# A change to a kernel

A Trainium2 kernel in raw Bass. Each change is traced through the code before it is run; then its result is given, and at the end why.

## The inputs

The reference program's inputs, by name, type and shape:

~~~text
x: float32 [2, 1024, 512]
ctx_1024: float32 [2, 2048, 512]
mask_Bx1xSxS2_ik1: int32 [2, 1, 1024, 2048]
L0_attn_wq: float32 [512, 512]
L0_attn_bq: float32 [512]
L0_attn_wk: float32 [128, 512]
L0_attn_bk: float32 [128]
L0_attn_wv: float32 [128, 512]
L0_attn_bv: float32 [128]
L0_attn_wo: float32 [512, 512]
L0_attn_bo: float32 [512]
L0_xattn_Wq: float32 [512, 512]
L0_xattn_bq: float32 [512]
L0_xattn_Wk: float32 [512, 512]
L0_xattn_bk: float32 [512]
L0_xattn_Wv: float32 [512, 512]
L0_xattn_bv: float32 [512]
L0_xattn_Wo: float32 [512, 512]
L0_xattn_bo: float32 [512]
L0_ffn_router_w: float32 [512, 8]
L0_ffn_router_b: float32 [8]
L0_ffn_expert_w: float32 [8, 512, 512]
L0_ffn_expert_b: float32 [8, 512]
~~~

## The kernel

This version passes the check below. Parts that the changes do not touch are left out, as marked.

~~~python
from contextlib import ExitStack
import concourse.bass as bass
from concourse import mybir
F32 = mybir.dt.float32
F32R = mybir.dt.float32r
BF16 = mybir.dt.bfloat16
I32 = mybir.dt.int32
U32 = mybir.dt.uint32
ALU = mybir.AluOpType
ACT = mybir.ActivationFunctionType
AX = mybir.AxisListType
RMAX = bass.bass_isa.ReduceOp.max
ds = bass.ds
P = 128
B, S, D = 2, 1024, 512
SK = 2048
T = B * S
H, HKV, DH = 16, 4, 32
KC = D // P
GK = 256
NG = SK // GK
E = 8
XT = T // P + E - 1
R = 3 * DH
EPS = 1e-5
SCALE = float(DH) ** -0.5
MASKED = -float(2 ** 100)
# ... lines 28 to 33 stand in the diff
BANK_A = 5
BANK_T = 7
def decoder_layer(nc, x, xT, ctxT, mask, wqT, bq, wkT, bk, wvT, bv, woT, bo,
                  xwqT, xbq, xwkT, xbk, xwvT, xbv, xwoT, xbo, rw, rb, ew, eb, out):
    with ExitStack() as ctx:
        def sb(name, shape, dt=F32):
            return ctx.enter_context(nc.sbuf_tensor(name, shape, dt))
        def sem(name):
            return ctx.enter_context(nc.semaphore(name))
        def dram(name, shape, dt=F32):
            return nc.dram_tensor(name, shape, dt, kind="Internal").ap()
        ps = ctx.enter_context(nc.psum_tensor("ps", [P, 8, 512], F32))
# ... lines 46 to 48 left out
        xk_sc = dram("xk_sc", (B * NG * H * R, GK))
        xv_sc = dram("xv_sc", (B * NG * H * P, 2 * DH))
        mask_sc = dram("mask_sc", (T, SK), BF16)
        att_sc = [dram(f"att_sc{a}", (B * H * P, 512)) for a in range(2)]
        rec_sc = [dram(f"rec_sc{a}", (B * H * 2, 512)) for a in range(2)]
        xs_sc, ys_sc = dram("xs_sc", (XT * P, D)), dram("ys_sc", (XT * P, D))
        x_sc = [dram(f"x_sc{a}", (T, D)) for a in range(2)]
        xw = sb("xw", [P, 5 * KC * D + KC * T])
        W = [xw[:, n * KC * D:(n + 1) * KC * D].rearrange("p (k n) -> p k n", k=KC) for n in range(5)]
        xt = xw[:, 5 * KC * D:].rearrange("p (k t) -> p k t", k=KC)
        bq_s, bk_s = sb("bq_s", [P, KC]), sb("bk_s", [P, 1])
        bv_s = sb("bv_s", [P, P])
        xbq_s, xbk_s = sb("xbq_s", [P, KC]), sb("xbk_s", [P, KC])
        xbv_s = sb("xbv_s", [P, D])
        bo_s = [sb(f"bo_s{a}", [P, D]) for a in range(2)]
        rw_s, rb_s, eb_s = sb("rw_s", [P, KC, E]), sb("rb_s", [P, E]), sb("eb_s", [E, D])
        ident = sb("ident", [P, P])
        neg_ident = sb("neg_ident", [P, P], BF16)
        iota8 = sb("iota8", [P, E])
# ... lines 68 to 73 stand in the diff
        mask0 = sb("mask0", [P, QT, GK], BF16)
        probs = sb("probs", [P, 2, S])
        hi = sb("hi", [P, 2, 512], F32R)
        lo = sb("lo", [P, 2, 512], F32R)
        m_part = sb("m_part", [P, QT, 2])
        m_rest = sb("m_rest", [P, QT])
        m_slot = sb("m_slot", [P, QT])
        m_fin = sb("m_fin", [P, 2, QT])
        m_row = sb("m_row", [QT, P], F32R)
        o_stage = sb("o_stage", [P, 2, 512])
        big = sb("big", [P, 10240])
# ... lines 85 to 104 stand in the diff
        tbl = sb("tbl", [1, 4], I32)
        st = sb("st", [P, 4, 6])
# ... lines 107 to 117 left out
        before = sb("before", [P, NT + 1, E])
# ... lines 119 to 125 left out
        tile_i = sb("tile_i", [1, XT], I32)
        steps = sb("steps", [P, NT])
        iotaT = sb("iotaT", [1, XT])
        earlier = sb("earlier", [P, P])
        ones = sb("ones", [P, P])
        zeros = sb("zeros", [P, D])
# ... lines 132 to 145 stand in the diff
        HEADJOBS = [j for j, (_, kind) in enumerate(JOBS) if kind != "v"]
        @block.sync
        def _(sp):
            sp.dma_start(W[1][:, :, 0:P], wkT.rearrange("(k p) n -> p k n", p=P)).then_inc(s["w_self"], 16)
# ... lines 150 to 166 stand in the diff
                    sp.dma_start(rows[c], src.bitcast(F32)).then_inc(done, 16)
            hj = vj = 0
            for j, (t, kind) in enumerate(JOBS):
                b, c0 = t // 2, (t % 2) * 512
                sp.wait_ge(s["pj_done"], j + 1)
                if kind == "v":
                    for i in range(4):
                        sp.dma_start(v_sc[b * HKV * P:(b + 1) * HKV * P, ((t % 2) * 4 + i) * DH:((t % 2) * 4 + i + 1) * DH]
# ... lines 175 to 177 left out
                    vj += 1
                else:
# ... lines 180 to 185 stand in the diff
            def load_head(pre, buf, qrow, krow, vrow, q, k, v, nk):
                sp.dma_start(qst[0:R, buf, :].bitcast(F32), q[ds(qrow, R), :]).then_inc(s[f"{pre}_stk{buf}"], 16)
                sp.dma_start(kst[0:R, buf, 0:nk].bitcast(F32), k[ds(krow, R), :]).then_inc(s[f"{pre}_stk{buf}"], 16)
                sp.dma_start(vst[:, buf, 0:nk // P, 0:DH], v[ds(vrow, P), 0:(nk // P) * DH]
                             .rearrange("p (c d) -> p c d", d=DH)).then_inc(s[f"{pre}_stk{buf}"], 16)
            def row_of_maxima(pre, buf, n):
                sp.wait_ge(s[f"{pre}_arow"], n + 2)
                sp.dma_start(qst[96:97, buf, :].rearrange("o (t c) -> o t c", t=QT).bitcast(F32),
# ... lines 194 to 199 stand in the diff
            def self_units(j, last=False):
                for g in range(4):
                    if not (last and g > 0):
                        sp.wait_ge(s["s_unit"], 4 * j + g + 1)
                        sp.sem_inc(s["passed"], 1)
# ... lines 205 to 225 stand in the diff
                    sp.dma_start(x_sc[a][t * 256:(t + 1) * 256, :].rearrange("(i p) n -> p i n", p=P), xnew[t % 2])\
                      .then_inc(s[f"o_yst{t % 2}"], 16)
                for t in range(8):
                    b, f, cols = t // 4, t // 2 % 2, slice(t % 2 * 256, t % 2 * 256 + 256)
                    if t >= 2:
                        sp.wait_ge(s["o_mm"], NT * a + 2 * t - 2)
# ... lines 232 to 236 left out
                    if t >= 2:
                        sp.wait_ge(s["o_add"], NT * a + 2 * t - 2)
# ... lines 239 to 241 left out
                        store(t - 3)
                for t in range(5, 8):
# ... lines 244 to 251 stand in the diff
                sp.wait_ge(s["pj_done"], len(JOBS) + j + 1)
                store_parts(xq_sc, (t // 2) * H + m * 4, slice((t % 2) * 512, (t % 2) * 512 + 512), hi[:, j % 2, :], lo[:, j % 2, :],
# ... lines 254 to 281 stand in the diff
            def rest_loads(b, n, h):
                r = rest[b]
                with sp.If(dense[b]):
                    with sp.Fori(1, NG) as slot:
                        sp.wait_ge(r["free"], n + slot)
                        sp.sem_inc(s["passed"], 1)
# ... lines 288 to 310 left out
                            sp.sem_inc(s["passed"], 1)
# ... lines 312 to 346 left out
        def _(pool):
# ... lines 348 to 364 left out
            nc.gpsimd.iota(steps[:, :], pattern=[[P, NT]], base=0, channel_multiplier=0,
                           allow_small_or_imprecise_dtypes=True).then_inc(s["consts"], 1)
            nc.gpsimd.iota(iotaT[:, :], pattern=[[1, XT]], base=0, channel_multiplier=0,
                           allow_small_or_imprecise_dtypes=True).then_inc(s["consts"], 1)
            nc.gpsimd.memset(ones[:, :], 1.0).then_inc(s["consts"], 1)
            nc.gpsimd.memset(zeros[:, :], 0.0).then_inc(s["consts"], 1)
# ... lines 371 to 391 stand in the diff
                pool.wait_ge(s[f"{pre}_acc"], u + 2)
                pool.sem_inc(s["passed"], 1)
# ... lines 394 to 400 stand in the diff
                for t in range(8):
                    pool.wait_ge(s[f"o_x{t % 2}"], 64 * a + 16 * (t // 2) + 16)
                    for i in range(2):
                        nc.gpsimd.tensor_tensor(xres[t % 2][:, i, :], xres[t % 2][:, i, :], bo_s[a][:, :], ALU.add).then_inc(s["o_xb"], 1)
            pool.wait_ge(s["bias"], 16 * 11)
# ... lines 406 to 429 left out
        def _(act):
            for pre in "sc":
                act.sem_inc(s[f"{pre}_exp"], 2)
# ... lines 433 to 439 stand in the diff
                if n >= 2:
                    act.wait_ge(s[f"pj_st{n % 2}"], 48 * (n // 2))
                bias = bk_s[:, 0:1] if kind == "k" else bq_s[:, kind:kind + 1]
                nc.scalar.activation(hi[:, n % 2, :], ps[:, j % 8, :], ACT.Identity, bias=bias).then_inc(s["pj_hi"], 1)
            def copy_maxima(pre, n):
                act.wait_ge(s[f"{pre}_at"], n + 3)
                act.wait_ge(s[f"{pre}_mrow"], 16 * n + 16)
                nc.scalar.activation(m_row[:, :], ps[0:QT, BANK_T, 0:P], ACT.Copy).then_inc(s[f"{pre}_arow"], 1)
            def exps(pre, n, c):
                act.wait_ge(s[f"{pre}_score"], n + 1)
                act.wait_ge(s[f"{pre}_pv"], n + 1)
                nc.scalar.activation(probs[:, c % 2, :].rearrange("p (a b) -> p a b", a=2),
                                     ps[:, BANK_S + 2 * (c % 2):BANK_S + 2 * (c % 2) + 2, :],
                                     ACT.Exp, scale=SCALE).then_inc(s[f"{pre}_exp"], 1)
            def unit_result(pre, u, par):
                act.wait_ge(s[f"{pre}_unit"], u + 2)
# ... lines 456 to 473 stand in the diff
                        act.wait_ge(s["o_tr"], n + 1)
                        nc.scalar.activation(xt[:, :, n % NT * P:(n % NT + 1) * P],
                                             ps[:, 4 + n % 4, :].rearrange("p (k t) -> p k t", k=KC), ACT.Copy).then_inc(s["o_xt"], 1)
                for t in range(8):
                    act.wait_ge(s["o_var"], 16 * a + 2 * t + 2)
                    nc.scalar.activation(sd[:, t % 2 * 2:t % 2 * 2 + 2, 0], mv[:, t % 2 * 2:t % 2 * 2 + 2, 1], ACT.Sqrt,
                                         bias=eps_s[:, 0:1]).then_inc(s["o_sd"], 1)
# ... lines 481 to 484 left out
            for j in range(16):
                act.wait_ge(s["pj_mm"], len(JOBS) + j + 1)
                if j >= 2:
                    act.wait_ge(s[f"pj_st{j % 2}"], 48 * (10 + j // 2))
                nc.scalar.activation(hi[:, j % 2, :], ps[:, j % 8, :], ACT.Identity, bias=xbq_s[:, j % 4:j % 4 + 1]).then_inc(s["pj_hi"], 1)
            act.wait_ge(s["tbl_ok"], 1)
# ... lines 491 to 503 stand in the diff
                        context_slot(kv[b], n)
            for b in range(B):
                copy_maxima("c", 16 * b)
                def cross_units(j, last=False):
# ... lines 508 to 517 stand in the diff
                            with act.Fori(0, NG - 1) as sl:
# ... lines 519 to 524 left out
                            act.sem_inc(s["passed"], 1)
# ... lines 526 to 545 left out
        def _(pe):
# ... lines 547 to 553 left out
            mm = nc.tensor.matmul
# ... lines 555 to 586 left out
            def transpose_maxima(pre, n, par):
                pe.wait_ge(s[f"{pre}_afin"], n + 2)
                pe.wait_ge(s[f"{pre}_arow"], n + 1)
                nc.tensor.transpose(ps[0:QT, BANK_T, 0:P], m_fin[:, par, :], ident[:, :]).then_inc(s[f"{pre}_at"], 1)
            def self_max(n, buf, i):
                for half in range(2):
                    pe.wait_ge(s["s_amax"], 16 * n + 2 * i + half + 1)
                    mm(ps[:, BANK_A + half, :], qst[0:96, buf, i * P:(i + 1) * P],
                       kst[0:96, buf, half * 512:half * 512 + 512], start=True, stop=True).then_inc(s["s_amm"], 1)
# ... lines 596 to 602 left out
            def self_units(j, last=False):
                for g in range(4):
                    u = 4 * j + g
                    ahead = not (last and g >= 2)
                    buf2 = (g + 2) % 4
                    pe.wait_ge(s["s_mrow"], 16 * u + 32)
                    for c in range(QT + 1):
                        if c < QT:
                            pe.wait_ge(s["s_exp"], 8 * u + c + 1)
                            scores(BANK_S + 2 * (c % 2), kst[:, g, :], g, c).then_inc(s["s_score"], 1)
                        if c == 2 and not (last and g == 3):
                            transpose_maxima("s", u + 1, (g + 1) % 2)
                        if c >= 1:
                            if c == 1:
                                pe.wait_ge(s["s_acc"], u + 1)
                            pe.wait_ge(s["s_exp"], 8 * u + c + 2)
                            weighted(vst[:, g, c - 1, :], (c - 1) % 2, c == 1, c == QT).then_inc(s["s_pv"], 1)
                        if ahead and c < QT:
                            if c == 0:
                                pe.wait_ge(s[f"s_stk{buf2}"], STK * (j + (g + 2) // 4) + STK)
# ... lines 623 to 630 stand in the diff
                    pe.wait_ge(s["w_out"], 16)
                    pe.wait_ge(s["s_acc"], 33)
                else:
                    pe.wait_ge(s["w_xo"], 16)
# ... lines 635 to 660 left out
            for j in range(16):
                if j >= 8:
                    pe.wait_ge(s["pj_done"], len(JOBS) + j - 7)
                for k in range(KC):
                    last = mm(ps[:, j % 8, :], W[3][:, k, (j % 4) * P:(j % 4 + 1) * P], xt[:, k, (j // 4) * 512:(j // 4 + 1) * 512],
                              start=(k == 0), stop=(k == KC - 1))
# ... lines 667 to 694 stand in the diff
                       start=(i == 0), stop=True, skip_group_check=True)
                for i in range(2):
                    last = mm(ps[:, bank, i * GK:(i + 1) * GK], neg_ident[:, :], masked[:, 2 * f + i, :],
# ... lines 698 to 703 left out
                    pe.sem_inc(s["passed"], 1)
# ... lines 705 to 713 left out
                    pe.sem_inc(s["passed"], 1)
# ... lines 715 to 717 left out
            for b in range(B):
# ... lines 719 to 723 left out
                def cross_units(j, last=False):
                    for g in range(4):
# ... lines 726 to 728 left out
                        if last and g == 3:
# ... lines 730 to 735 stand in the diff
                            scores(BANK_S + 2 * c, kst[:, g, :], g, c, masked=mask0).then_inc(s["c_score"], 1)
# ... lines 737 to 744 stand in the diff
                        r = rest[b]
                        taken = before + 7 if ahead else before
                        with pe.If(dense[b]):
                            with pe.Fori(0, NG - 1) as sl:
# ... lines 749 to 804 left out
        def _(dve):
            for pre in "sc":
                dve.sem_inc(s[f"{pre}_amax"], 2)
# ... lines 808 to 829 stand in the diff
                    dve.wait_ge(s["pj_mm"], j + 1)
# ... lines 831 to 837 left out
                else:
                    dve.wait_ge(s["pj_hi"], n + 1)
                    if n >= 2:
                        dve.wait_ge(s[f"pj_st{n % 2}"], 48 * (n // 2))
                    bias = bk_s[:, 0:1] if kind == "k" else bq_s[:, kind:kind + 1]
                    nc.vector.scalar_tensor_tensor(out=lo[:, n % 2, :], in0=ps[:, j % 8, :], scalar=bias,
# ... lines 844 to 863 stand in the diff
                    nc.vector.tensor_reduce(m_fin[:, par, :], m_part[:, :, :], AX.X, ALU.max).then_inc(s["s_afin"], 1)
                else:
                    nc.vector.tensor_tensor(m_fin[:, par, :], m_slot[:, :], m_rest[:, :], ALU.max).then_inc(s["c_afin"], 1)
            def self_max(n, par):
                dve.wait_ge(s["s_afin"], n + 1)
                for k in range(2 * QT):
                    dve.wait_ge(s["s_amm"], 16 * n + k + 1)
# ... lines 871 to 882 stand in the diff
                        dve.wait_ge(s["o_tr"], NT * a + 2 * t - 2)
                    for i in range(2):
                        n = NT * a + 2 * t + i
                        dve.wait_ge(s["o_mm"], n + 1)
                        dve.wait_ge(s["o_xb"], n + 1)
                        nc.vector.tensor_tensor(xnew[t % 2][:, i, :], ps[:, n % 4, :], xres[t % 2][:, i, :], ALU.add).then_inc(s["o_add"], 1)
# ... lines 889 to 909 left out
                        nc.vector.tensor_tensor(onum[t % 2], onum[t % 2], orec[t % 2], ALU.mult).then_inc(s["o_ready"], 1)
# ... lines 911 to 914 left out
            for j in range(16):
                dve.wait_ge(s["pj_hi"], len(HEADJOBS) + j + 1)
                if j >= 2:
                    dve.wait_ge(s[f"pj_st{j % 2}"], 48 * (10 + j // 2))
# ... lines 919 to 956 stand in the diff
                n = 16 * b + a
                with dve.If(dense[b]):
# ... lines 959 to 970 left out
                    dve.sem_inc(s["passed"], 1)
# ... lines 972 to 998 left out
            for i in range(NT):
                ins = nc.vector.max(mx8[:, i, :], ex[:, i, :])
            flag(ins)
            for i in range(NT):
                ins = nc.vector.max_index(ix8[:, i, :], mx8[:, i, :], ex[:, i, :])
# ... lines 1004 to 1092 left out
~~~

## The check

Each version is built for the chip and then run in the instruction-level simulator with its race detector on. The run must end, and the outputs must be finite and agree with the reference within bounds. A version can fail by a data race, a semaphore race, a deadlock, NaN or inf, wrong values, a read of memory that it has not written, or a refusal by the build. The simulator fills memory that was never written with NaN and refuses most reads of bytes that still belong to an earlier tile.

## Change 1, to the kernel above

~~~diff
--- before.py
+++ after.py
@@ -28,6 +28,7 @@
 QT = S // P
 NT = T // P
 NB = 4
+KV_ST = (4 * 3 + 2) * 16
 STK = 3 * 16
 BANK_S = 0
 BANK_O = 4
@@ -68,6 +69,7 @@
         qst = sb("qst", [97, NB, S], F32R)
         kst = sb("kst", [97, NB, S], F32R)
         vst = sb("vst", [P, NB, QT, 2 * DH])
+        den_s = sb("den_s", [P, B, P])
         kx = sb("kx", [97, GK], F32R)
         vx = sb("vx", [P, 2, 2 * DH])
         mx = sb("mx", [P, QT, GK], BF16)
@@ -85,20 +87,19 @@
         mask_i = big[:, 0:4096].bitcast(I32).rearrange("p (n k) -> p n k", n=2)
         mask_b = big[:, 4096:6144].bitcast(BF16).rearrange("p (n k) -> p n k", n=2)
         v_stage = big[:, 6144:7168].rearrange("p (n c) -> p n c", n=2)
-        cx = big[:, 0:1024].rearrange("p (k t) -> p k t", k=KC)
-        cv_stage = big[:, 1024:2048].rearrange("p (c n) -> p c n", c=2)
+        cx = [big[:, 7168 + n * 1024:8192 + n * 1024].rearrange("p (k t) -> p k t", k=KC) for n in range(2)]
+        cv_stage = big[:, 9216:10240].rearrange("p (c n) -> p c n", c=2)
         onum = [big[:, n * 1024:(n + 1) * 1024].rearrange("p (c t) -> p c t", c=KC) for n in range(2)]
         orec = [big[:, 2048 + n * 1024:3072 + n * 1024].rearrange("p (c t) -> p c t", c=KC) for n in range(2)]
         xres = [big[:, 4096 + n * 1024:5120 + n * 1024].rearrange("p (i n) -> p i n", i=2) for n in range(2)]
         xnew = [big[:, 6144 + n * 1024:7168 + n * 1024].rearrange("p (i n) -> p i n", i=2) for n in range(2)]
-        den_s = big[:, 8192:8448]
         y = big[:, 0:8192].rearrange("p (i n) -> p i n", i=NT)
         wselT = vst[0:E, :, :, :].rearrange("p b c d -> p (b c d)").rearrange("p (i t) -> p i t", i=NT)
         xs = probs[:, :, :].rearrange("p a b -> p (a b)").rearrange("p (n t) -> p n t", n=4)
         xsT = big[:, 8192:9216].rearrange("p (n k t) -> p n k t", n=2, k=KC)
         hi4 = hi[:, :, :].rearrange("p a b -> p (a b)").rearrange("p (m t) -> p m t", m=4)
         lo4 = lo[:, :, :].rearrange("p a b -> p (a b)").rearrange("p (m t) -> p m t", m=4)
-        grp = sb("grp", [P, B, QT, NG + 1])
+        grp = sb("grp", [P, NT, NG + 1])
         grp_m = sb("grp_m", [P, B, NG + 1])
         grp_r = sb("grp_r", [P, B, NG + 1])
         fl = sb("fl", [1, 8, NG])
@@ -132,14 +133,14 @@
         eps_s = sb("eps_s", [P, 1])
         names = """consts w_self xt0 xt1 xt2 xt3 bias w_out w_xq w_xk w_xv w_xo
             pj_mm pj_hi pj_done pj_st0 pj_st1 pv_st0 pv_st1
-            mask_in0 mask_in1 mask_eq mask_red mask_st0 mask_st1 grp_ok grp_all flag tbl_ok
+            mask_in0 mask_in1 mask_eq mask_red mask_st grp_ok grp_all flag tbl_ok
             s_stk0 s_stk1 s_stk2 s_stk3 s_unit s_score s_exp s_pv s_acc s_amm s_amax s_afin s_at s_arow s_mrow s_out s_free
             c_stk0 c_stk1 c_stk2 c_stk3 c_unit c_score c_exp c_pv c_acc c_amm c_amax c_afin c_at c_arow c_mrow c_out c_free c_mask
-            r_den r_rec r_out o_num0 o_num1 o_ready o_x0 o_x1 o_xb o_mm o_add o_st o_var o_sd o_rs o_y o_yst0 o_yst1 o_tr o_xt
+            r_den0 r_den1 r_rec r_out o_num0 o_num1 o_ready o_x0 o_x1 o_xb o_mm o_add o_st o_var o_sd o_rs o_y o_yst0 o_yst1 o_tr o_xt
             passed f_w f_lg f_l f_ex f_sel f_cum f_te f_wt f_wtc f_bmm f_y f_zero f_sc f_xs0 f_xs1 f_xs2 f_xs3 f_tr f_xc f_mm f_oc
             f_ga0 f_ga1 f_ga2 f_ga3 f_os0 f_os1 f_acc f_st f_var f_sd f_rs f_n f_out f_x""".split()
         s = {n: sem(n) for n in names}
-        kv = [{n: sem(f"{n}_kv{i}") for n in "ctx mm hi done st".split()} for i in range(3)]
+        kv = [{n: sem(f"{n}_kv{i}") for n in "ctx mm hi done st".split()} for i in range(4)]
         rest = [{n: sem(f"{n}_rest{b}") for n in "load free amm amax top score exp pv".split()} for b in range(B)]
         block = ctx.enter_context(nc.Block())
         JOBS = [(t, kind) for t in range(T // 512) for kind in ("k", "v", 0, 1, 2, 3)]
@@ -150,17 +151,12 @@
             sp.dma_start(xt[:, :, 0:512], xT[:, 0:512].rearrange("(k p) t -> p k t", p=P)).then_inc(s["xt0"], 16)
             sp.dma_start(W[1][:, :, P:2 * P], wvT.rearrange("(k p) n -> p k n", p=P)).then_inc(s["w_self"], 16)
             sp.dma_start(W[0][:, :, :], wqT.rearrange("(k p) n -> p k n", p=P)).then_inc(s["w_self"], 16)
-            for dst, src in ((bq_s, bq), (bk_s, bk), (xbq_s, xbq), (xbk_s, xbk), (eb_s, eb)):
+            for dst, src in ((bq_s, bq), (bk_s, bk)):
                 sp.dma_start(dst[:, :], src).then_inc(s["bias"], 16)
-            for dst, src in ((bv_s, bv), (xbv_s, xbv), (bo_s[0], bo), (bo_s[1], xbo), (rb_s, rb)):
-                sp.dma_start(dst[:, :], src.broadcast_to([P, src.shape[1]])).then_inc(s["bias"], 16)
-            sp.dma_start(rw_s[:, :, :], rw.rearrange("(k p) e -> p k e", p=P)).then_inc(s["bias"], 16)
+            sp.dma_start(bv_s[:, :], bv.broadcast_to([P, P])).then_inc(s["bias"], 16)
             for t in range(1, 4):
                 sp.dma_start(xt[:, :, t * 512:(t + 1) * 512],
                              xT[:, t * 512:(t + 1) * 512].rearrange("(k p) t -> p k t", p=P)).then_inc(s[f"xt{t}"], 16)
-            sp.dma_start(W[2][:, :, :], woT.rearrange("(k p) n -> p k n", p=P)).then_inc(s["w_out"], 16)
-            sp.dma_start(W[3][:, :, :], xwqT.rearrange("(k p) n -> p k n", p=P)).then_inc(s["w_xq"], 16)
-            sp.dma_start(W[4][:, :, :], xwoT.rearrange("(k p) n -> p k n", p=P)).then_inc(s["w_xo"], 16)
             def store_parts(dst, head, cols, high, low, keys, done):
                 rows = dst[ds(head * R, 4 * R), cols].rearrange("(h c d) t -> c h d t", c=3, d=DH)
                 for c, src in enumerate((high, low, high) if keys else (high, high, low)):
@@ -180,6 +176,11 @@
                     part, row = (k_sc, b * HKV) if kind == "k" else (q_sc, b * H + kind * 4)
                     store_parts(part, row, slice(c0, c0 + 512), hi[:, hj % 2, :], lo[:, hj % 2, :], kind == "k", s[f"pj_st{hj % 2}"])
                     hj += 1
+            for dst, src in ((xbq_s, xbq), (xbk_s, xbk), (eb_s, eb)):
+                sp.dma_start(dst[:, :], src).then_inc(s["bias"], 16)
+            for dst, src in ((xbv_s, xbv), (bo_s[0], bo), (bo_s[1], xbo), (rb_s, rb)):
+                sp.dma_start(dst[:, :], src.broadcast_to([P, src.shape[1]])).then_inc(s["bias"], 16)
+            sp.dma_start(rw_s[:, :, :], rw.rearrange("(k p) e -> p k e", p=P)).then_inc(s["bias"], 16)
             for n in range(2):
                 sp.wait_ge(s[f"pj_st{n}"], 48 * hj // 2)
                 sp.wait_ge(s[f"pv_st{n}"], 64 * vj // 2)
@@ -194,6 +195,7 @@
                              m_row[:, :].bitcast(F32)).then_inc(s[f"{pre}_mrow"], 16)
             def self_load(u4, g):
                 load_head("s", g, u4 * (4 * R) + g * R, u4 * R, u4 * P, q_sc, k_sc, v_sc, S)
+            sp.wait_ge(s["consts"], 15)
             for g in range(3):
                 self_load(0, g)
             row_of_maxima("s", 0, 0)
@@ -205,21 +207,49 @@
                         self_load(j + (g + 3) // 4, (g + 3) % 4)
                     if not (last and g == 3):
                         row_of_maxima("s", (g + 1) % 4, 4 * j + g + 1)
-            with sp.Fori(0, 7) as j:
+            with sp.Fori(0, 5) as j:
                 self_units(j)
+            sp.wait_ge(s["pj_mm"], len(JOBS))
+            for w, src, done in ((W[0], xwkT, "w_xk"), (W[1], xwvT, "w_xv"), (W[2], woT, "w_out"), (W[3], xwqT, "w_xq"), (W[4], xwoT, "w_xo")):
+                sp.dma_start(w, src.rearrange("(k p) n -> p k n", p=P)).then_inc(s[done], 16)
+            sp.wait_ge(s["tbl_ok"], 1)
+            dense = [sp.value_load(tbl[0:1, b:b + 1], min_val=0, max_val=1) for b in range(B)]
+            group = [sp.value_load(tbl[0:1, 2 + b:3 + b], min_val=0, max_val=NG - 1) for b in range(B)]
+            def context_load(k, b, g, buf):
+                sp.dma_start(cx[buf], ctxT[:, ds(g * GK + b * SK, GK)].rearrange("(k p) t -> p k t", p=P)).then_inc(k["ctx"], 16)
+            def context_store(k, b, slot):
+                for m in range(4):
+                    store_parts(xk_sc, slot * H + (b * NG * H + 4 * m), slice(0, GK), hi4[:, m, :], lo4[:, m, :], True, k["st"])
+                for c in range(2):
+                    sp.dma_start(xv_sc[ds(slot * H * P + b * NG * H * P, H * P), c * DH:(c + 1) * DH].rearrange("(h p) d -> p h d", p=P),
+                                 cv_stage[:, c, :].rearrange("p (h d) -> p h d", d=DH)).then_inc(k["st"], 16)
+            for b in range(B):
+                context_load(kv[2 + b], b, group[b], b)
+            self_units(5)
+            for b in range(B):
+                sp.wait_ge(kv[2 + b]["done"], 7)
+                context_store(kv[2 + b], b, 0)
+            def sums_load(a, b):
+                sp.wait_ge(s[f"{'sc'[a]}_out"], 16 * H * (b + 1))
+                sp.dma_start(den_s[:, b, :], att_sc[a].rearrange("(b n r) (c t) -> b r n c t", b=B, r=2 * DH, c=4)[b, DH])\
+                  .then_inc(s[f"r_den{b}"], 16)
+            def sums_store(a, b):
+                sp.wait_ge(s["r_rec"], 2 * a + b + 1)
+                sp.dma_start(rec_sc[a].rearrange("(b n) (c t) -> b (n c) t", b=B, c=4)[b], den_s[:, b, :]).then_inc(s["r_out"], 16)
+                sp.wait_ge(s["r_out"], 16 * (2 * a + b) + 16)
+            sums_load(0, 0)
+            self_units(6)
+            sums_store(0, 0)
             self_units(7, last=True)
-            sp.wait_ge(s["pj_mm"], len(JOBS))
-            sp.dma_start(W[0][:, :, :], xwkT.rearrange("(k p) n -> p k n", p=P)).then_inc(s["w_xk"], 16)
-            sp.dma_start(W[1][:, :, :], xwvT.rearrange("(k p) n -> p k n", p=P)).then_inc(s["w_xv"], 16)
             def out_stage(a):
                 att = att_sc[a].rearrange("(b c h f r) t -> b h f r c t", b=B, c=KC, h=4, f=2)
                 rec = rec_sc[a].rearrange("(b c h f) t -> b h f c t", b=B, c=KC, h=4)
-                sp.wait_ge(s[f"{'sc'[a]}_out"], 16 * B * H)
-                sp.dma_start(den_s,
-                             att_sc[a].rearrange("(n r) (c t) -> r n c t", r=2 * DH, c=2)[DH]).then_inc(s["r_den"], 16)
-                sp.wait_ge(s["r_rec"], a + 1)
-                sp.dma_start(rec_sc[a].rearrange("n (c t) -> (n c) t", c=2), den_s).then_inc(s["r_out"], 16)
-                sp.wait_ge(s["r_out"], 16 * a + 16)
+                if a == 1:
+                    sums_load(a, 0)
+                sums_load(a, 1)
+                if a == 1:
+                    sums_store(a, 0)
+                sums_store(a, 1)
                 res = x if a == 0 else x_sc[0]
                 def store(t):
                     sp.wait_ge(s["o_y"], NT * a + 2 * t + 2)
@@ -244,8 +274,6 @@
                     store(t)
                 for n in range(2):
                     sp.wait_ge(s[f"o_yst{n}"], 64 * a + 64)
-            for n in range(2):
-                sp.wait_ge(s[f"mask_st{n}"], 16 * NT // 2)
             out_stage(0)
             for j in range(16):
                 t, m = j // 4, j % 4
@@ -254,28 +282,21 @@
                             False, s[f"pj_st{j % 2}"])
             for n in range(2):
                 sp.wait_ge(s[f"pj_st{n}"], 48 * 18)
-            sp.wait_ge(s["tbl_ok"], 1)
-            dense = [sp.value_load(tbl[0:1, b:b + 1], min_val=0, max_val=1) for b in range(B)]
-            group = [sp.value_load(tbl[0:1, 2 + b:3 + b], min_val=0, max_val=NG - 1) for b in range(B)]
-            def context_slot(k, n, b, slot, g):
+            def context_rest(k, n, b, slot):
                 sp.wait_ge(k["done"], 6 * n + 1)
                 sp.sem_inc(s["passed"], 1)
-                sp.dma_start(cx, ctxT[:, ds(g * GK + b * SK, GK)].rearrange("(k p) t -> p k t", p=P)).then_inc(k["ctx"], 16)
+                context_load(k, b, slot, 0)
                 sp.wait_ge(k["done"], 6 * n + 7)
                 sp.sem_inc(s["passed"], 1)
-                for m in range(4):
-                    store_parts(xk_sc, slot * H + (b * NG * H + 4 * m), slice(0, GK), hi4[:, m, :], lo4[:, m, :], True, k["st"])
-                for c in range(2):
-                    sp.dma_start(xv_sc[ds(slot * H * P + b * NG * H * P, H * P), c * DH:(c + 1) * DH].rearrange("(h p) d -> p h d", p=P),
-                                 cv_stage[:, c, :].rearrange("p (h d) -> p h d", d=DH)).then_inc(k["st"], 16)
-                sp.wait_ge(k["st"], 224 * n + 448)
+                context_store(k, b, slot)
+                sp.wait_ge(k["st"], KV_ST * n + 2 * KV_ST)
                 sp.sem_inc(s["passed"], 1)
             for b in range(B):
-                context_slot(kv[2], b, b, 0, group[b])
+                sp.wait_ge(kv[2 + b]["st"], 2 * KV_ST)
             for b in range(B):
                 with sp.If(dense[b]):
                     with sp.Fori(1, NG) as g:
-                        context_slot(kv[b], g - 1, b, g, g)
+                        context_rest(kv[b], g - 1, b, g)
             def cross_load(b, row4, g):
                 load_head("c", g, b * H * R + row4 * (4 * R) + g * R, b * NG * H * R + row4 * (4 * R) + g * R,
                           b * NG * H * P + row4 * 4 * P + g * P, xq_sc, xk_sc, xv_sc, GK)
@@ -371,21 +392,6 @@
             pool.wait_ge(s["consts"], 14)
             nc.gpsimd.affine_select(out=earlier[:, :], in_=ones[:, :], compare_op=ALU.is_gt, fill=0.0, base=0,
                                     pattern=[[1, P]], channel_multiplier=-1).then_inc(s["consts"], 1)
-            pool.dma_start(xs_sc.rearrange("(n p) d -> p n d", p=P),
-                           zeros[:, :].rearrange("p (o d) -> p o d", o=1).broadcast_to([P, XT, D])).then_inc(s["f_zero"], 16)
-            for i in range(NT + 1):
-                if i < NT:
-                    if i >= 2:
-                        pool.wait_ge(s["mask_eq"], i - 1)
-                    pool.dma_start(mask_i[:, i % 2, :], mask[i * P:(i + 1) * P, :]).then_inc(s[f"mask_in{i % 2}"], 16)
-                if i >= 1:
-                    pool.wait_ge(s["mask_eq"], i)
-                    pool.dma_start(mask_sc[(i - 1) * P:i * P, :], mask_b[:, (i - 1) % 2, :]).then_inc(s[f"mask_st{(i - 1) % 2}"], 16)
-            for n in range(2):
-                pool.wait_ge(s[f"mask_st{n}"], 16 * NT // 2)
-            pool.wait_ge(s["grp_ok"], 1)
-            nc.gpsimd.partition_all_reduce(grp_r[:, :, :].rearrange("p b g -> p (b g)"),
-                                           grp_m[:, :, :].rearrange("p b g -> p (b g)"), P, RMAX).then_inc(s["grp_all"], 1)
             for pre in "sc":
                 pool.sem_inc(s[f"{pre}_free"], 2)
             def store_unit(pre, a, u, par):
@@ -394,7 +400,34 @@
                 pool.dma_start(att_sc[a][ds(u * P, P), :], o_stage[:, par, :]).then_inc(s[f"{pre}_out"], 16)
                 pool.wait_ge(s[f"{pre}_out"], u * 16 + 16)
                 pool.sem_inc(s[f"{pre}_free"], 1)
-            with pool.Fori(0, 16) as j:
+            def mask_load(i, par):
+                pool.dma_start(mask_i[:, par, :], mask[ds(i * P, P), :]).then_inc(s[f"mask_in{par}"], 16)
+            def mask_pair(j, last=False):
+                for par in range(2):
+                    i = 2 * j + par
+                    if not (last and par == 1):
+                        mask_load(i + 1, 1 - par)
+                    pool.wait_ge(s[f"mask_in{par}"], 16 * j + 16)
+                    pool.wait_ge(s["mask_red"], i + 1)
+                    pool.sem_inc(s["passed"], 1)
+                    nc.gpsimd.tensor_scalar(mask_b[:, par, :], mask_i[:, par, :], 1.0, None, ALU.is_equal).then_inc(s["mask_eq"], 1)
+                    pool.wait_ge(s["mask_eq"], i + 1)
+                    pool.sem_inc(s["passed"], 1)
+                    pool.dma_start(mask_sc[ds(i * P, P), :], mask_b[:, par, :]).then_inc(s["mask_st"], 16)
+                    pool.wait_ge(s["mask_st"], i * 16 + 16)
+                    pool.sem_inc(s["passed"], 1)
+                    store_unit("s", 0, i, par)
+            pool.wait_ge(s["xt3"], 16)
+            mask_load(0, 0)
+            with pool.Fori(0, 7) as j:
+                mask_pair(j)
+            mask_pair(7, last=True)
+            pool.wait_ge(s["grp_ok"], 1)
+            nc.gpsimd.partition_all_reduce(grp_r[:, :, :].rearrange("p b g -> p (b g)"),
+                                           grp_m[:, :, :].rearrange("p b g -> p (b g)"), P, RMAX).then_inc(s["grp_all"], 1)
+            pool.dma_start(xs_sc.rearrange("(n p) d -> p n d", p=P),
+                           zeros[:, :].rearrange("p (o d) -> p o d", o=1).broadcast_to([P, XT, D])).then_inc(s["f_zero"], 16)
+            with pool.Fori(8, 16) as j:
                 for par in range(2):
                     store_unit("s", 0, 2 * j + par, par)
             def residuals(a):
@@ -433,7 +466,7 @@
                 act.sem_inc(s[f"{pre}_acc"], 1)
                 act.sem_inc(s[f"{pre}_arow"], 1)
                 act.sem_inc(s[f"{pre}_mrow"], 16)
-            act.wait_ge(s["bias"], 16 * 11)
+            act.wait_ge(s["bias"], 16 * 3)
             for n, j in enumerate(HEADJOBS):
                 t, kind = JOBS[j]
                 act.wait_ge(s["pj_mm"], j + 1)
@@ -456,18 +489,29 @@
                 act.wait_ge(s[f"{pre}_free"], u + 1)
                 nc.scalar.activation(o_stage[:, par, :], ps[:, BANK_O, :], ACT.Copy).then_inc(s[f"{pre}_acc"], 1)
             copy_maxima("s", 0)
-            for b in range(B):
-                def self_units(j, last=False):
-                    for g in range(4):
-                        u = 16 * b + 4 * j + g
-                        for c in range(QT):
-                            if c == 2 and not (last and g == 3 and b == B - 1):
-                                copy_maxima("s", u + 1)
-                            exps("s", 8 * u + c, c)
-                        unit_result("s", u, g % 2)
-                with act.Fori(0, 3) as j:
-                    self_units(j)
-                self_units(3, last=True)
+            def self_units(j, last=False):
+                for g in range(4):
+                    u = 4 * j + g
+                    for c in range(QT):
+                        if c == 2 and not (last and g == 3):
+                            copy_maxima("s", u + 1)
+                        exps("s", 8 * u + c, c)
+                    unit_result("s", u, g % 2)
+            def context_slot(k, n):
+                for m in range(4):
+                    act.wait_ge(k["mm"], 6 * n + m + 1)
+                    act.wait_ge(k["st"], KV_ST * n + KV_ST)
+                    nc.scalar.activation(hi4[:, m, :], ps[:, m, 0:GK], ACT.Identity, bias=xbk_s[:, m:m + 1]).then_inc(k["hi"], 1)
+            with act.Fori(0, 6) as j:
+                self_units(j)
+            act.wait_ge(s["bias"], 16 * 11)
+            for n in range(2):
+                act.wait_ge(s[f"pj_st{n}"], 48 * 10)
+            context_slot(kv[2], 0)
+            act.wait_ge(kv[2]["st"], 2 * KV_ST)
+            context_slot(kv[3], 0)
+            self_units(6)
+            self_units(7, last=True)
             def norm_stage(a):
                 def turned(t):
                     for n in range(NT * a + 2 * t, NT * a + 2 * t + 2):
@@ -491,13 +535,6 @@
             dense = [act.value_load(tbl[0:1, b:b + 1], min_val=0, max_val=1) for b in range(B)]
             for n in range(2):
                 act.wait_ge(s[f"pj_st{n}"], 48 * 18)
-            def context_slot(k, n):
-                for m in range(4):
-                    act.wait_ge(k["mm"], 6 * n + m + 1)
-                    act.wait_ge(k["st"], 224 * n + 224)
-                    nc.scalar.activation(hi4[:, m, :], ps[:, m, 0:GK], ACT.Identity, bias=xbk_s[:, m:m + 1]).then_inc(k["hi"], 1)
-            for b in range(B):
-                context_slot(kv[2], b)
             for b in range(B):
                 with act.If(dense[b]):
                     with act.Fori(0, NG - 1) as n:
@@ -508,10 +545,10 @@
                     for g in range(4):
                         u = 4 * j + g
                         n = 16 * b + u
+                        if not (last and g == 3):
+                            copy_maxima("c", n + 1)
                         exps("c", 2 * n, 0)
                         exps("c", 2 * n + 1, 1)
-                        if not (last and g == 3):
-                            copy_maxima("c", n + 1)
                         r = rest[b]
                         with act.If(dense[b]):
                             act.wait_ge(s["c_pv"], 2 * n + 3)
@@ -623,8 +660,29 @@
                             self_max(u + 2, buf2, c)
                     pe.wait_ge(s["s_pv"], 8 * u + 10)
                     pe.sem_inc(s["s_unit"], 1)
-            with pe.Fori(0, 7) as j:
+            def context_slot(k_, n, buf, bank_free=None):
+                pe.wait_ge(k_["ctx"], 16 * n + 16)
+                for m in range(4):
+                    if bank_free is not None:
+                        pe.wait_ge(bank_free, m + 2)
+                    for k in range(KC):
+                        last = mm(ps[:, m, 0:GK], W[0][:, k, m * P:(m + 1) * P], cx[buf][:, k, :], start=(k == 0), stop=(k == KC - 1))
+                    last.then_inc(k_["mm"], 1)
+                for c in range(2):
+                    if bank_free is not None:
+                        pe.wait_ge(bank_free, c + 6)
+                    for k in range(KC):
+                        last = mm(ps[:, BANK_A + c, :], cx[buf][:, k, c * P:(c + 1) * P], W[1][:, k, :], start=(k == 0), stop=(k == KC - 1))
+                    last.then_inc(k_["mm"], 1)
+            with pe.Fori(0, 6) as j:
                 self_units(j)
+            pe.wait_ge(s["w_xk"], 16)
+            pe.wait_ge(s["w_xv"], 16)
+            pe.wait_ge(s["s_amax"], 16 * 26 + 2)
+            context_slot(kv[2], 0, 0)
+            context_slot(kv[3], 0, 1, kv[2]["done"])
+            pe.wait_ge(kv[3]["done"], 7)
+            self_units(6)
             self_units(7, last=True)
             def out_stage(a, w):
                 if a == 0:
@@ -667,28 +725,13 @@
                 last.then_inc(s["pj_mm"], 1)
             pe.wait_ge(s["tbl_ok"], 1)
             dense = [pe.value_load(tbl[0:1, b:b + 1], min_val=0, max_val=1) for b in range(B)]
-            pe.wait_ge(s["w_xk"], 16)
-            pe.wait_ge(s["w_xv"], 16)
             pe.wait_ge(s["pj_done"], len(JOBS) + 16)
-            def context_slot(k_, n):
-                pe.wait_ge(k_["ctx"], 16 * n + 16)
-                for m in range(4):
-                    for k in range(KC):
-                        last = mm(ps[:, m, 0:GK], W[0][:, k, m * P:(m + 1) * P], cx[:, k, :], start=(k == 0), stop=(k == KC - 1))
-                    last.then_inc(k_["mm"], 1)
-                for c in range(2):
-                    for k in range(KC):
-                        last = mm(ps[:, 4 + c, :], cx[:, k, c * P:(c + 1) * P], W[1][:, k, :], start=(k == 0), stop=(k == KC - 1))
-                    last.then_inc(k_["mm"], 1)
-            for b in range(B):
-                context_slot(kv[2], b)
             for b in range(B):
                 with pe.If(dense[b]):
                     with pe.Fori(0, NG - 1) as n:
-                        context_slot(kv[b], n)
+                        context_slot(kv[b], n, 0)
                         pe.wait_ge(kv[b]["done"], n * 6 + 7)
                         pe.sem_inc(s["passed"], 1)
-            pe.wait_ge(kv[2]["done"], 13)
             def max_pair(bank, q_buf, keys, masked, f):
                 for i in range(2):
                     mm(ps[:, bank, i * GK:(i + 1) * GK], qst[0:96, q_buf, (2 * f + i) * P:(2 * f + i + 1) * P], keys,
@@ -730,6 +773,8 @@
                             before = before - 7
                         ahead = not (last and g >= 2)
                         buf2 = (g + 2) % 4
+                        if not (last and g == 3):
+                            transpose_maxima("c", n + 1, (g + 1) % 2)
                         pe.wait_ge(s["c_mrow"], 16 * n + 32)
                         for c in range(2):
                             pe.wait_ge(s["c_exp"], 2 * n + c + 1)
@@ -737,8 +782,6 @@
                         if ahead:
                             pe.wait_ge(s[f"c_stk{buf2}"], STK * (4 * b + j + (g + 2) // 4) + STK)
                             cross_max(b, u + 2, buf2, before)
-                        if not (last and g == 3):
-                            transpose_maxima("c", n + 1, (g + 1) % 2)
                         pe.wait_ge(s["c_acc"], n + 1)
                         pe.wait_ge(s["c_exp"], 2 * n + 3)
                         weighted(vst[:, g, 0, :], 0, True, True).then_inc(s["c_pv"], 1)
@@ -808,22 +851,11 @@
                 dve.sem_inc(s[f"{pre}_afin"], 1)
             for k in kv:
                 dve.sem_inc(k["done"], 1)
-                dve.sem_inc(k["st"], 224)
+                dve.sem_inc(k["st"], KV_ST)
             for r in rest:
                 dve.sem_inc(r["amax"], 1)
-            dve.wait_ge(s["bias"], 16 * 11)
-            tile = [0]
-            def mask_tile():
-                i = tile[0]
-                tile[0] += 1
-                dve.wait_ge(s[f"mask_in{i % 2}"], 16 * (i // 2 + 1))
-                if i >= 2:
-                    dve.wait_ge(s[f"mask_st{i % 2}"], 16 * (i // 2))
-                    dve.wait_ge(s["mask_red"], i - 1)
-                nc.vector.tensor_scalar(mask_b[:, i % 2, :], mask_i[:, i % 2, :], 1.0, None, ALU.is_equal).then_inc(s["mask_eq"], 1)
-                dve.wait_ge(s["mask_eq"], i + 1)
-                nc.vector.tensor_reduce(grp[:, i // QT, i % QT, 0:NG], mask_b[:, i % 2, :].rearrange("p (g k) -> p g k", g=NG),
-                                        AX.X, ALU.min).then_inc(s["mask_red"], 1)
+            dve.sem_inc(s["mask_red"], 2)
+            dve.wait_ge(s["bias"], 16 * 3)
             n = v = 0
             for j, (t, kind) in enumerate(JOBS):
                 if kind == "v":
@@ -844,20 +876,6 @@
                                                    in1=hi[:, n % 2, :].bitcast(F32), op0=ALU.add, op1=ALU.subtract)\
                       .then_inc(s["pj_done"], 1)
                     n += 1
-                if j >= 4 and tile[0] < NT:
-                    mask_tile()
-            while tile[0] < NT:
-                mask_tile()
-            dve.wait_ge(s["mask_red"], NT)
-            step = [0]
-            def flag(ins):
-                step[0] += 1
-                ins.then_inc(s["flag"], 1)
-                dve.wait_ge(s["flag"], step[0])
-            flag(nc.vector.tensor_reduce(grp[:, :, :, NG], grp[:, :, :, 0:NG], AX.X, ALU.min))
-            flag(nc.vector.tensor_scalar(grp[:, :, :, 0:NG], grp[:, :, :, 0:NG], -1.0, 1.0, ALU.mult, ALU.add))
-            nc.vector.tensor_reduce(grp_m[:, :, :], grp[:, :, :, :].rearrange("p b i g -> p b g i"), AX.X, ALU.max)\
-              .then_inc(s["grp_ok"], 1)
             def final_max(pre, n, par, src):
                 dve.wait_ge(s[f"{pre}_at"], n + 1)
                 if pre == "s":
@@ -871,12 +889,72 @@
                     nc.vector.reduce_max(m_part[:, k // 2, k % 2:k % 2 + 1], ps[:, BANK_A + k % 2, :], AX.X).then_inc(s["s_amax"], 1)
                 dve.wait_ge(s["s_amax"], 16 * n + 18)
                 final_max("s", n, par, None)
-            with dve.Fori(0, 16) as j:
+            def mask_groups(i, par):
+                dve.wait_ge(s["mask_eq"], i + 1)
+                nc.vector.tensor_reduce(grp[:, :, :].rearrange("p i g -> p (i g)")[:, ds(i * (NG + 1), NG)],
+                                        mask_b[:, par, :].rearrange("p (g k) -> p g k", g=NG), AX.X, ALU.min)\
+                  .then_inc(s["mask_red"], 1)
+            self_max(0, 0)
+            self_max(1, 1)
+            with dve.Fori(0, 8) as j:
+                for par in range(2):
+                    self_max(2 * j + 2 + par, par)
+                    mask_groups(2 * j + par, par)
+            dve.wait_ge(s["mask_red"], NT + 2)
+            step = [0]
+            def flag(ins):
+                step[0] += 1
+                ins.then_inc(s["flag"], 1)
+                dve.wait_ge(s["flag"], step[0])
+            flag(nc.vector.tensor_reduce(grp[:, :, NG], grp[:, :, 0:NG], AX.X, ALU.min))
+            flag(nc.vector.tensor_scalar(grp[:, :, 0:NG], grp[:, :, 0:NG], -1.0, 1.0, ALU.mult, ALU.add))
+            nc.vector.tensor_reduce(grp_m[:, :, :], grp[:, :, :].rearrange("p (b i) g -> p b g i", b=B), AX.X, ALU.max)\
+              .then_inc(s["grp_ok"], 1)
+            self_max(18, 0)
+            self_max(19, 1)
+            dve.wait_ge(s["grp_all"], 1)
+            for b in range(B):
+                g = grp_r[0:1, b, :]
+                flag(nc.vector.reduce_sum(fl[:, b, 0:1], g[:, 0:NG], AX.X))
+                flag(nc.vector.tensor_scalar(fl[:, b, 1:2], g[:, NG:NG + 1], 2.0, fl[:, b, 0:1], ALU.mult, ALU.add))
+                flag(nc.vector.tensor_scalar(fl[:, b, 2:3], fl[:, b, 1:2], 1.5, None, ALU.is_gt))
+                flag(nc.vector.tensor_tensor(fl[:, 2 + b, :], g[:, 0:NG], iota8[0:1, :], ALU.mult))
+                flag(nc.vector.reduce_max(fl[:, b, 3:4], fl[:, 2 + b, :], AX.X))
+                flag(nc.vector.tensor_scalar(fl[:, b, 4:5], fl[:, b, 2:3], -1.0, 1.0, ALU.mult, ALU.add))
+                flag(nc.vector.tensor_tensor(fl[:, b, 5:6], fl[:, b, 4:5], fl[:, b, 3:4], ALU.mult))
+                flag(nc.vector.tensor_copy(tbl[:, b:b + 1], fl[:, b, 2:3]))
+                flag(nc.vector.tensor_copy(tbl[:, 2 + b:3 + b], fl[:, b, 5:6]))
+            dve.sem_inc(s["tbl_ok"], 1)
+            dense = [dve.value_load(tbl[0:1, b:b + 1], min_val=0, max_val=1) for b in range(B)]
+            with dve.Fori(10, 13) as j:
+                self_max(2 * j, 0)
+                self_max(2 * j + 1, 1)
+            def context_slot(k, n):
+                for m in range(4):
+                    dve.wait_ge(k["hi"], 4 * n + m + 1)
+                    nc.vector.scalar_tensor_tensor(out=lo4[:, m, :], in0=ps[:, m, 0:GK], scalar=xbk_s[:, m:m + 1],
+                                                   in1=hi4[:, m, :].bitcast(F32), op0=ALU.add, op1=ALU.subtract)\
+                      .then_inc(k["done"], 1)
+                for c in range(2):
+                    dve.wait_ge(k["mm"], 6 * n + 5 + c)
+                    nc.vector.tensor_tensor(cv_stage[:, c, :], ps[:, BANK_A + c, :], xbv_s[:, :], ALU.add).then_inc(k["done"], 1)
+            dve.wait_ge(s["bias"], 16 * 11)
+            for n in range(2):
+                dve.wait_ge(s[f"pj_st{n}"], 48 * 10)
+            context_slot(kv[2], 0)
+            dve.wait_ge(kv[2]["st"], 2 * KV_ST)
+            context_slot(kv[3], 0)
+            self_max(26, 0)
+            self_max(27, 1)
+            dve.wait_ge(s["r_den0"], 16)
+            nc.vector.reciprocal(den_s[:, 0, :], den_s[:, 0, :]).then_inc(s["r_rec"], 1)
+            with dve.Fori(14, 16) as j:
                 self_max(2 * j, 0)
                 self_max(2 * j + 1, 1)
             def out_stage(a):
-                dve.wait_ge(s["r_den"], 16 * a + 16)
-                nc.vector.reciprocal(den_s, den_s).then_inc(s["r_rec"], 1)
+                for b in range(1 - a, B):
+                    dve.wait_ge(s[f"r_den{b}"], 16 * a + 16)
+                    nc.vector.reciprocal(den_s[:, b, :], den_s[:, b, :]).then_inc(s["r_rec"], 1)
                 def sums(t):
                     if t >= 2:
                         dve.wait_ge(s[f"o_yst{t % 2}"], 64 * a + 16 * (t // 2))
@@ -919,38 +997,12 @@
                 nc.vector.scalar_tensor_tensor(out=lo[:, j % 2, :], in0=ps[:, j % 8, :], scalar=xbq_s[:, j % 4:j % 4 + 1],
                                                in1=hi[:, j % 2, :].bitcast(F32), op0=ALU.add, op1=ALU.subtract)\
                   .then_inc(s["pj_done"], 1)
-            dve.wait_ge(s["grp_all"], 1)
-            for b in range(B):
-                g = grp_r[0:1, b, :]
-                flag(nc.vector.reduce_sum(fl[:, b, 0:1], g[:, 0:NG], AX.X))
-                flag(nc.vector.tensor_scalar(fl[:, b, 1:2], g[:, NG:NG + 1], 2.0, fl[:, b, 0:1], ALU.mult, ALU.add))
-                flag(nc.vector.tensor_scalar(fl[:, b, 2:3], fl[:, b, 1:2], 1.5, None, ALU.is_gt))
-                flag(nc.vector.tensor_tensor(fl[:, 2 + b, :], g[:, 0:NG], iota8[0:1, :], ALU.mult))
-                flag(nc.vector.reduce_max(fl[:, b, 3:4], fl[:, 2 + b, :], AX.X))
-                flag(nc.vector.tensor_scalar(fl[:, b, 4:5], fl[:, b, 2:3], -1.0, 1.0, ALU.mult, ALU.add))
-                flag(nc.vector.tensor_tensor(fl[:, b, 5:6], fl[:, b, 4:5], fl[:, b, 3:4], ALU.mult))
-                flag(nc.vector.tensor_copy(tbl[:, b:b + 1], fl[:, b, 2:3]))
-                flag(nc.vector.tensor_copy(tbl[:, 2 + b:3 + b], fl[:, b, 5:6]))
-            dve.sem_inc(s["tbl_ok"], 1)
-            dense = [dve.value_load(tbl[0:1, b:b + 1], min_val=0, max_val=1) for b in range(B)]
             for n in range(2):
                 dve.wait_ge(s[f"pj_st{n}"], 48 * 18)
-            def context_slot(k, n):
-                for m in range(4):
-                    dve.wait_ge(k["hi"], 4 * n + m + 1)
-                    nc.vector.scalar_tensor_tensor(out=lo4[:, m, :], in0=ps[:, m, 0:GK], scalar=xbk_s[:, m:m + 1],
-                                                   in1=hi4[:, m, :].bitcast(F32), op0=ALU.add, op1=ALU.subtract)\
-                      .then_inc(k["done"], 1)
-                for c in range(2):
-                    dve.wait_ge(k["mm"], 6 * n + 5 + c)
-                    nc.vector.tensor_tensor(cv_stage[:, c, :], ps[:, 4 + c, :], xbv_s[:, :], ALU.add).then_inc(k["done"], 1)
-            for b in range(B):
-                dve.wait_ge(kv[2]["st"], 224 * b + 224)
-                context_slot(kv[2], b)
             for b in range(B):
                 with dve.If(dense[b]):
                     with dve.Fori(0, NG - 1) as n:
-                        dve.wait_ge(kv[b]["st"], n * 224 + 224)
+                        dve.wait_ge(kv[b]["st"], n * KV_ST + KV_ST)
                         context_slot(kv[b], n)
             def cross_max(b, a, par):
                 r = rest[b]
~~~

### Trace

1. Hunks in order.
- Constants: `KV_ST` = (4*3+2)*16 = 224.
- Buffers: `den_s` leaves `big` and becomes [P,2,128]. `cx[0]` is big 7168..8192, `cx[1]` 8192..9216, `cv_stage` 9216..10240. `grp` becomes [P,16,9].
- Semaphores: `mask_st` single, `r_den0/1`, and a fourth `kv` set.
- sync: only 3 bias loads come first, 8 later. The five W loads, the table wait and two context slots move into the self phase. `den_s` is handled per batch.
- gpsimd: mask pipeline inside the first 16 `store_unit` trips, with compare on gpsimd; zero fill later.
- scalar, tensor: units 0..23, then `context_slot(kv[2])` and `context_slot(kv[3])`, then units 24..31; vector: `self_max` 0..25, the two slots, then `self_max` 26..31. Vector gets `mask_groups` in the self phase and the `tbl` flag arithmetic early.
- Cross phase: `transpose_maxima` and `copy_maxima` move ahead of the scores and exps.

2. Space and semaphores. Names count 120, kv 20, rest 16, so 156 of the 256 on the core, of which some are reserved. SBUF grows by 1024 bytes for `den_s`; part of the allocation is not printed, so no total can be formed.

3. Bias counts. 2+1 = 3 loads meet `16 * 3`; 3+4+1 more make 11. Could a later load meet the early wait? The later ones are issued after `pj_done` for the jobs, which vector gives only after its own bias wait and after scalar's `pj_hi`. Ordered. `bo_s` is read by gpsimd after `store_unit` 31, which follows scalar's wait on `16 * 11`.

4. Mask pipeline. `mask_red` starts at 2. Trip i=0 needs 1, i=1 needs 2, and i=2 needs 3, which is `mask_groups(0)`, the last reader of `mask_b[0]`. The middle trip i=8 needs 9, groups 0..6 done. Last, i=15 needs 16, groups 0..13 done. `mask_i[1-par]` is reloaded after `mask_eq` reached i. `mask_in{par}` has 16j before the wait for 16j+16, so one DMA can meet it. The last trip skips the load of tile 16. Stores are waited one by one through `mask_st`. The gpsimd operands are all SBUF.

5. Does that lock with vector? `mask_groups(i)` comes after `self_max(i+2)`, which needs unit i on tensor. Unit i needs gpsimd stores only to about i-3, whose masks need groups to i-5. No cycle. `grp_ok` follows groups 15; `self_max(18)` and `(19)` precede the `grp_all` wait, so tensor reaches unit 17 while gpsimd only needs unit 15. `ds(i * (NG + 1), NG)` writes 8 columns, i=15 ending at 143 of 144.

6. sync order. After j=4 it has issued loads to unit 22 and maxima for unit 20. `tbl_ok` needs store 15 and `self_max(19)`, both reachable. `self_units(5)` issues loads to 26 and maxima for 24; unit 23 on tensor needs neither anything later nor the context stores. Then sync waits for `done` 7 of kv[2], which tensor, scalar and vector reach after unit 23.

7. PSUM banks in the context slots. Banks 0..3: the last `weighted` of unit 23 waits `s_exp` 8*23+10, all exps finished. Banks 5 and 6: `s_amax` >= 418 = 2+16*26, so maxima for 24 and 25 are drained. The second slot waits `kv[2]["done"]` m+2 for bank m and c+6 for bank 5+c; with initial 1 and one increment per piece these match. `kv[3]["done"]` 7 closes it before unit 24.

8. Denominators. `s_out` 256 is the first 16 stores, serialized by gpsimd's own waits. `r_rec` goes 1, 2, 3, 4 against 2a+b+1; `r_out` reaches 16, 32, 48, 64. [32,4,128] elements fill den_s[:, b, :] of 128x128. Sync issues `sums_load(0, 0)` before `self_units(6)`, so vector's `r_den0` wait cannot lock.

9. Staging in `hi4`/`lo4`. Before kv[2], both writers wait `pj_st` 480. Between kv[2] and kv[3], scalar and vector both wait `kv[2]["st"]` 448. What protects the bytes after kv[3]? Sync issues `context_store(kv[3], 1, 0)`: twelve DMAs that read `hi4` and `lo4`, plus two reading `cv_stage`, reported on `kv[3]["st"]`.

10. The next writer of those bytes is the cross query projection: `nc.scalar.activation(hi[:, j % 2, :], ...)` at j=0 and j=1. Its waits are `pj_mm` and, only for `j >= 2`, `pj_st`. Vector's `lo` write waits `pj_hi` and likewise `pj_st` only from j=2. `hi4` is a view of `hi`, so j=0 covers m=0,1 and j=1 covers m=2,3.

11. Does another wait cover it? The only wait for `kv[3]["st"]` at 448 is sync's `sp.wait_ge(kv[2 + b]["st"], 2 * KV_ST)`, placed after `out_stage(0)` and after all 16 projection stores, hence after the overwrites. Scalar's wait on `kv[3]["st"]` asks only for the initial 224, and vector has none. The omitted lines stand unchanged from code where `kv` had three entries, so they cannot name kv[3]. Later DMAs from sync (`sums_load`, `sums_store`) are waited on, but the Trainium skill's DMA page says completion is not FIFO per issuing engine and that only the DMA's own full semaphore count means it has finished. Queue order therefore does not order these reads.

12. `cv_stage` and `cx`: the dense branch's loads come after sync's 448 wait, so those are ordered. `cx[0]` over `xnew[1]` is ordered by `o_yst` and by vector's `pj_done`. Removed `mask_st` waits on sync are covered by `s_out` 512, issued after gpsimd waited every mask store. Cross maxima moved earlier: `c_afin` for n+1 comes from the preceding pass, and `m_row` is guarded by `c_mrow`; parts of that loop are not printed.

13. Weighing. Counts, banks and cycles close. The remaining fault is an unordered write-after-read: kv[3]'s store DMAs read `hi`/`lo` while the first two projection jobs overwrite them, with no wait between. In time the stores probably finish long before, so values would hold; a happens-before detector should report it. It would escape only if same-queue order were credited to those DMAs. The forecast is a data race.

Verdict before the run: it fails with a data race (chance of passing: 32 in 100).

### Result

The version passed the check.

## Why change 1 passed

A near version failed with a data race:

~~~text
RaceCondition: Single-core race (core 0)
WRITE(vst) without proper synchronization with prior op WRITE(vst) which is Pool instruction #7, but this WRITE is only synchronized with Pool instructions through #4. The current op is SDMA packets on HWDGE queue of SP (qSPDynamicHW) engines 0,1,2,3,4,5,6,7,8,9,10,11,12,13,14,15 (#96 on engine 0).
Prior Instruction I-2866 :  PL Memset out=[dt.float32@vst_set:[[2048, 128], [1, 2048]]] mode=Const constant=1065353216  update:S[consts]++1
[cut]
~~~

From that version to this one:

~~~diff
--- before.py
+++ after.py
@@ -196,4 +196,5 @@
             def self_load(u4, g):
                 load_head("s", g, u4 * (4 * R) + g * R, u4 * R, u4 * P, q_sc, k_sc, v_sc, S)
+            sp.wait_ge(s["consts"], 15)
             for g in range(3):
                 self_load(0, g)
~~~

The easiest place to break is the first `self_load`. Its `vst` DMA writes columns 0 to 31 of buffers that Pool first fills with a memset of ones (the message's constant 1065353216 is 1.0).

Before the change, vector's `mask_tile()` ran between projection jobs and waited on `mask_in0`/`mask_in1`. Pool issued those loads only after `pool.wait_ge(s["consts"], 14)`. The order then reached sync through `pj_done`, so no direct wait was needed. The change moves the compare to Pool and leaves vector's mask reductions until after the projection jobs, which drops that path.

The near version shows the result: the SP DMA's `WRITE(vst)` against the `Memset` that updates `S[consts]`, with Pool known only through #4 while the memset is #7. The only differing line is `sp.wait_ge(s["consts"], 15)`. The `affine_select`, issued after the wait for 14, gives the fifteenth increment.

The `kv[3]` stores hold too, likely as follows. After issuing them sync waits for `r_out` in `sums_store(0, 0)`. The DMA page says each semaphore increment is strongly ordered behind all earlier writes of its SDMA engine. A later DMA of the same queue on all 16 engines at full count therefore covers them, and `xt` for the query projection depends on sync's later loads.

On a chip. No chip run of this version is shown, and a pass in the simulator leaves that open.

The trace in hindsight. The forecast was wrong. Step 11 took "completion is not FIFO per issuing engine" as settling that no later DMA can order the stores. The same page limits this: a later k = 1 DMA says nothing about an earlier k = 16 one, but every increment lands only after that engine's earlier writes. The `sums_store` DMA moves a 128-partition `den_s[:, b, :]` to 128 rows, so k should be 16, and `sp.wait_ge(s["r_out"], 16 * (2 * a + b) + 16)` takes the full count. Step 10's listing of direct waits is right, but step 11's conclusion that nothing orders these reads is not; step 13 repeats it as "no wait between". The passing version likely does not have this second fault.

No step visited `sp.wait_ge(s["consts"], 15)`. Step 1 omits it, and step 12 lists only `mask_st` among the removed waits, missing the order that `mask_tile()`'s `mask_in` waits carried to sync.

To carry over. When work that carried a wait is moved off an engine, trace which set-up writes that wait ordered indirectly, and find the direct wait or the chain that replaces it. Before calling DMA reads unordered, check for a later full-count wait on a DMA of the same queue covering the same SDMA engines.
